# Reworked set-up phase: bias products moved to the Pool engine in place, the transposed projection weight staged in the input buffer, and the set-up jobs on the side PSUM banks regrouped

A Trainium2 kernel in raw Bass, reviewed for correctness before it was run.

## The reference

~~~python
import numpy as np
import jax
import jax.numpy as jnp
def _softmax(x, axis=-1):
    return jax.nn.softmax(x, axis=axis)
def _gelu(x):
    return jax.nn.gelu(x, approximate=True)
def _silu(x):
    return jax.nn.silu(x)
def _sigmoid(x):
    return jax.nn.sigmoid(x)
def _layernorm(x, axis=-1, eps=1e-5):
    m = jnp.mean(x, axis=axis, keepdims=True)
    v = jnp.var(x, axis=axis, keepdims=True)
    return (x - m) / jnp.sqrt(v + eps)
def _scatter_add(tgt, idx, src, axis=0):
    return tgt.at[idx].add(src)
def _segment_sum(src, seg, n):
    return jax.ops.segment_sum(src, seg, n)
kernel_name = 'mk_conv_seq_d1_conv_nchw512_04324b'
def setup_inputs(seed: int = 0):
    np.random.seed(seed)
    _w = jnp.asarray
    def _rec_inputs():
        import jax
        import jax.numpy as jnp
        _gk = jax.random.key(seed)
        x = 7.22e-05 + 1 * jax.random.normal(jax.random.fold_in(_gk, 1), (16, 512, 32, 32), jnp.float32)
        return x
    x = _rec_inputs()
    def _L0_conv_setup():
        import jax, jax.numpy as jnp
        import numpy as np
        B, C, H, W = (16, 512, 32, 32)
        G = 8
        EPS = 1e-05
        key = jax.random.key(seed)
        ks = jax.random.split(key, 6)
        s = 1.0 / np.sqrt(C)
        return {'x': jax.random.normal(ks[0], (B, C, H, W), jnp.float32), 'gamma': jnp.ones((C,), jnp.float32), 'beta': jnp.zeros((C,), jnp.float32), 'wq': jax.random.normal(ks[1], (C, C), jnp.float32) * s, 'bq': jnp.zeros((C,), jnp.float32), 'wk': jax.random.normal(ks[2], (C, C), jnp.float32) * s, 'bk': jnp.zeros((C,), jnp.float32), 'wv': jax.random.normal(ks[3], (C, C), jnp.float32) * s, 'bv': jnp.zeros((C,), jnp.float32), 'wp': jax.random.normal(ks[4], (C, C), jnp.float32) * s, 'bp': jnp.zeros((C,), jnp.float32)}
    _L0_conv_all = _L0_conv_setup()
    _L0_conv_in = {k: v for k, v in _L0_conv_all.items() if k in ('gamma', 'beta', 'wq', 'bq', 'wk', 'bk', 'wv', 'bv', 'wp', 'bp', )}
    del _L0_conv_all
    return {
        "x": x,
        "L0_conv_gamma": _L0_conv_in["gamma"],
        "L0_conv_beta": _L0_conv_in["beta"],
        "L0_conv_wq": _L0_conv_in["wq"],
        "L0_conv_bq": _L0_conv_in["bq"],
        "L0_conv_wk": _L0_conv_in["wk"],
        "L0_conv_bk": _L0_conv_in["bk"],
        "L0_conv_wv": _L0_conv_in["wv"],
        "L0_conv_bv": _L0_conv_in["bv"],
        "L0_conv_wp": _L0_conv_in["wp"],
        "L0_conv_bp": _L0_conv_in["bp"],
    }
def reference(x, L0_conv_gamma, L0_conv_beta, L0_conv_wq, L0_conv_bq, L0_conv_wk, L0_conv_bk, L0_conv_wv, L0_conv_bv, L0_conv_wp, L0_conv_bp):
    import jax
    import jax.numpy as jnp
    def _L0_conv_ref(x, gamma, beta, wq, bq, wk, bk, wv, bv, wp, bp):
        import jax, jax.numpy as jnp
        import numpy as np
        B, C, H, W = (16, 512, 32, 32)
        G = 8
        EPS = 1e-05
        b, c, h, w = x.shape
        n = h * w
        xg = x.reshape(b, G, c // G, n)
        mean = xg.mean(axis=(2, 3), keepdims=True)
        var = xg.var(axis=(2, 3), keepdims=True)
        xn = ((xg - mean) * jax.lax.rsqrt(var + EPS)).reshape(b, c, n)
        xn = xn * gamma[:, None] + beta[:, None]
        q = jnp.einsum('oc,bcn->bon', wq, xn) + bq[:, None]
        k = jnp.einsum('oc,bcn->bon', wk, xn) + bk[:, None]
        v = jnp.einsum('oc,bcn->bon', wv, xn) + bv[:, None]
        scale = 1.0 / c ** 0.5
        attn = jax.nn.softmax(jnp.einsum('bci,bcj->bij', q, k) * scale, axis=-1)
        out = jnp.einsum('bcj,bij->bci', v, attn)
        out = jnp.einsum('oc,bcn->bon', wp, out) + bp[:, None]
        return x + out.reshape(b, c, h, w)
    def _gn(v, G=32, eps=1e-5):
        B_, C_, H_, W_ = v.shape
        g = v.reshape(B_, G, C_ // G, H_, W_)
        m = jnp.mean(g, axis=(2, 3, 4), keepdims=True)
        s = jnp.var(g, axis=(2, 3, 4), keepdims=True)
        return ((g - m) / jnp.sqrt(s + eps)).reshape(v.shape)
    def _ln_c(v, eps=1e-6):
        m = jnp.mean(v, axis=1, keepdims=True)
        s = jnp.var(v, axis=1, keepdims=True)
        return (v - m) / jnp.sqrt(s + eps)
    def _ln_t(v, eps=1e-5):
        m = jnp.mean(v, axis=-1, keepdims=True)
        s = jnp.var(v, axis=-1, keepdims=True)
        return (v - m) / jnp.sqrt(s + eps)
    def _to_tokens(v):
        B_, C_, H_, W_ = v.shape
        return v.reshape(B_, C_, H_ * W_).transpose(0, 2, 1)
    def _from_tokens(t, like):
        B_, C_, H_, W_ = like.shape
        return t.transpose(0, 2, 1).reshape(B_, C_, H_, W_)
    x = _L0_conv_ref(x, L0_conv_gamma, L0_conv_beta, L0_conv_wq, L0_conv_bq, L0_conv_wk, L0_conv_bk, L0_conv_wv, L0_conv_bv, L0_conv_wp, L0_conv_bp)
    return x
_drawn_inputs = setup_inputs
def setup_inputs(seed=0):
    import zlib
    import numpy as np
    out = dict(_drawn_inputs(seed))
    spreads = {'L0_conv_gamma': (1.0, 0.2),
     'L0_conv_beta': (0.0, 0.1),
     'L0_conv_bq': (0.0, 0.8),
     'L0_conv_bk': (0.0, 0.8),
     'L0_conv_bv': (0.0, 0.1),
     'L0_conv_bp': (0.0, 0.1)}
    factors = {}
    for name, (base, spread) in spreads.items():
        noise = np.random.default_rng([zlib.crc32(name.encode()), seed]).standard_normal(out[name].shape)
        drawn = base * np.exp(spread * noise) if base else spread * noise
        out[name] = jnp.asarray(drawn.astype(out[name].dtype))
    for name, factor in factors.items():
        out[name] = (out[name] * factor).astype(out[name].dtype)
    return out
~~~

## The kernel before

This version passed the check below.

~~~python
from contextlib import ExitStack
import concourse.bass as bass
from concourse import mybir
def groupnorm_attention(nc, x, wq, wk, wv, wp_t, vectors, out):
    f32 = mybir.dt.float32
    f32r = mybir.dt.float32r
    ALU = mybir.AluOpType
    ACT = mybir.ActivationFunctionType
    AX = mybir.AxisListType
    P = 128
    B, C, N = x.shape
    GROUPS = 8
    EPS = 1e-5
    CT = C // P
    NT = N // P
    H = 512
    NH = N // H
    GC = C // GROUPS
    SCALE = float(C) ** -0.5
    JT = H // P
    assert NH == 2 and C == H and P % GC == 0
    SETUP_JOBS = 4
    JOBS = CT + NT + NT // 2 + CT
    Y0, S0 = 0, CT
    Z0 = S0 + NT
    V0 = Z0 + NT // 2
    assert JOBS % 2 == 0 and SETUP_JOBS % 2 == 0
    SETUP_SIDE = 4
    SIDE_T = 1
    SIDE_STAT = SIDE_T + 2 * NT
    SIDES = SIDE_STAT + 2
    ctx = ExitStack()
    with ctx:
        def sb(name, shape, dt=f32):
            return ctx.enter_context(nc.sbuf_tensor(name, shape, dt))
        def sem(name):
            return ctx.enter_context(nc.semaphore(name))
        x_in = sb("x_in", [P, CT, N])
        x_res = sb("x_res", [P, 2, N])
        xn_hi, xn_lo = sb("xn_hi", [P, CT, N], f32r), sb("xn_lo", [P, CT, N], f32r)
        yz_hi, yz_lo = sb("yz_hi", [P, CT * N], f32r), sb("yz_lo", [P, CT * N], f32r)
        at_hi, at_lo = sb("at_hi", [P, NT, N], f32r), sb("at_lo", [P, NT, N], f32r)
        m_hi, m_lo = sb("m_hi", [P, CT, C], f32r), sb("m_lo", [P, CT, C], f32r)
        n_hi, n_lo = sb("n_hi", [P, CT, C], f32r), sb("n_lo", [P, CT, C], f32r)
        work = sb("work", [P, 4, N])
        r_part = sb("r_part", [P, N])
        ident = sb("ident", [P, P])
        group_mean = sb("group_mean", [P, P])
        ones_r = sb("ones_r", [P, P], f32r)
        vec = sb("vec", [P, 6, CT])
        gamma, beta, bq, bk, bv, bp = (vec[:, n, :] for n in range(6))
        w_col, u_col = sb("w_col", [P, CT]), sb("u_col", [P, CT])
        r_const = sb("r_const", [P, 1])
        g_col = sb("g_col", [P, CT])
        bqk = sb("bqk", [P, CT])
        stats = sb("stats", [P, CT, NH, 6])
        mean_var = sb("mean_var", [P, CT, 2])
        mean_g, dev, sq, sqv, var_g = (sb(n, [P, CT]) for n in ("mean_g", "dev", "sq", "sqv", "var_g"))
        half_neg, rstd, x_scale, ms, x_shift = (
            sb(n, [P, CT]) for n in ("half_neg", "rstd", "x_scale", "ms", "x_shift"))
        neg_max, row_sum, row_inv = (sb(n, [P, NT]) for n in ("neg_max", "row_sum", "row_inv"))
        y_hi, y_lo = (t[:, :].rearrange("p (c n) -> p c n", c=CT) for t in (yz_hi, yz_lo))
        z_hi, z_lo = (t[:, :].rearrange("p (t c) -> p t c", t=NT) for t in (yz_hi, yz_lo))
        PB = 3
        prob = [work[:, n, :] for n in range(PB)]
        r_row = work[:, PB, :]
        ones = ones_r[:, :].bitcast(f32)
        wk_in, wq_in = (work[:, 2 * n:2 * n + 2, :].rearrange("p a (b c) -> p (a b) c", c=C) for n in range(2))
        wv_in = x_res[:, :, :].rearrange("p a (b c) -> p (a b) c", c=C)
        wp_in = wk_in
        parts_hi, parts_lo = (
            [t[:, 2 * n:2 * n + 2, :].rearrange("p a (b c) -> p (a b) c", c=C) for n in range(4)]
            for t in (at_hi, at_lo))
        WK, WQ, WV, WP = range(4)
        wb_part = [r_part[:, n * C:(n + 1) * C] for n in range(2)]
        acc = [ctx.enter_context(nc.psum_tensor(f"acc{n}", [P, N], f32)) for n in range(2)]
        side = ctx.enter_context(nc.psum_tensor("side", [P, NH, H], f32))
        vec_loaded = sem("vec_loaded")
        wk_loaded, wq_loaded = ([sem(f"{w}{k}_loaded") for k in range(CT)] for w in ("wk", "wq"))
        wv_loaded, wp_loaded = sem("wv_loaded"), sem("wp_loaded")
        x_loaded = [sem(f"x_loaded{n}") for n in range(CT)]
        res_loaded = [sem(f"res_loaded{n}") for n in range(2)]
        out_stored = [sem(f"out_stored{n}") for n in range(2)]
        consts_ready = sem("consts_ready")
        ident_zeroed = sem("ident_zeroed")
        setup_ready = sem("setup_ready")
        group_mean_zeroed = sem("group_mean_zeroed")
        wb_part_ready = sem("wb_part_ready")
        vectors_ready = sem("vectors_ready")
        qk_hi_ready, qk_lo_ready = sem("qk_hi_ready"), sem("qk_lo_ready")
        vp_hi_ready, vp_lo_ready = sem("vp_hi_ready"), sem("vp_lo_ready")
        acc_filled, acc_hi_ready, acc_drained = sem("acc_filled"), sem("acc_hi_ready"), sem("acc_drained")
        side_filled, side_hi_ready, side_drained = sem("side_filled"), sem("side_hi_ready"), sem("side_drained")
        exp_ready, inv_ready, prob_ready = sem("exp_ready"), sem("inv_ready"), sem("prob_ready")
        stats_ready, mean_ready = sem("stats_ready"), sem("mean_ready")
        norm_step, rstd_ready = sem("norm_step"), sem("rstd_ready")
        xn_ready, xn_hi_ready, xn_lo_ready = sem("xn_ready"), sem("xn_hi_ready"), sem("xn_lo_ready")
        x_used = sem("x_used")
        r_hi_ready, r_lo_ready = sem("r_hi_ready"), sem("r_lo_ready")
        gates = sem("gates")
        NORM_STEPS = 6
        block = ctx.enter_context(nc.Block())
        def images(eng, image):
            with eng.Fori(0, B - 1) as b:
                image(b, True)
            image(B - 1, False)
        @block.sync
        def _(sp):
            weight = lambda w: w.rearrange("(t p) c -> p t c", p=P)
            for k in range(CT):
                sp.dma_start(wk_in[:, k, :], wk[k * P:(k + 1) * P, :]).then_inc(wk_loaded[k], 16)
                sp.dma_start(wq_in[:, k, :], wq[k * P:(k + 1) * P, :]).then_inc(wq_loaded[k], 16)
                if k == 0:
                    sp.dma_start(vec[:, :, :], vectors.rearrange("p (n c) -> p n c", n=6)).then_inc(vec_loaded, 16)
            def load_x(b):
                for c in range(CT):
                    sp.dma_start(x_in[:, c, :], x[b, c * P:(c + 1) * P, :]).then_inc(x_loaded[c], 16)
            load_x(0)
            sp.dma_start(wv_in, weight(wv)).then_inc(wv_loaded, 16)
            sp.wait_ge(qk_lo_ready, 2 * CT)
            sp.wait_ge(wb_part_ready, CT)
            sp.dma_start(wp_in, weight(wp_t)).then_inc(wp_loaded, 16)
            sp.wait_ge(vp_lo_ready, 1)
            def load_res(b, c):
                sp.dma_start(x_res[:, c % 2, :], x[b, c * P:(c + 1) * P, :]).then_inc(res_loaded[c % 2], 16)
            def image(b, more):
                if more:
                    sp.wait_ge(x_used, CT * b + CT)
                    load_x(b + 1)
                for c in range(CT):
                    sp.wait_ge(acc_drained, SETUP_JOBS + JOBS * b + V0 + c + 1)
                    sp.dma_start(out[b, c * P:(c + 1) * P, :], x_res[:, c % 2, :]).then_inc(out_stored[c % 2], 16)
                    if c + 2 < CT:
                        sp.wait_ge(out_stored[c % 2], 16 * (CT // 2) * b + 16 * (c // 2 + 1))
                        load_res(b, c + 2)
                for c in range(2):
                    sp.wait_ge(out_stored[c], 16 * (CT // 2) * b + 16 * (CT // 2))
                    if more:
                        load_res(b + 1, c)
            for c in range(2):
                load_res(0, c)
            images(sp, image)
        @block.gpsimd
        def _(pool):
            pool.memset(ident[:, :], 0.0).then_inc(ident_zeroed, 1)
            pool.memset(ones, 1.0).then_inc(consts_ready, 1)
            pool.memset(half_neg[:, :], -0.5).then_inc(ident_zeroed, 1)
            pool.wait_ge(ident_zeroed, 1)
            pool.affine_select(out=ident[:, :], in_=ident[:, :], compare_op=ALU.not_equal, fill=1.0,
                               base=0, pattern=[[-1, P]], channel_multiplier=1).then_inc(consts_ready, 1)
            pool.wait_ge(ident_zeroed, 2)
            def rsqrt(n, var_drained):
                pool.wait_ge(side_drained, var_drained)
                pool.tensor_tensor(rstd[:, :], var_g[:, :], half_neg[:, :], ALU.pow).then_inc(rstd_ready, 1)
            rsqrt(0, 3)
            with pool.Fori(0, B - 1) as b:
                rsqrt(b + 1, SETUP_SIDE + SIDES * b + SIDES)
        @block.tensor
        def _(pe):
            def claim(job):
                if not isinstance(job, int) or job >= 2:
                    pe.wait_ge(acc_drained, job - 1)
            def passes(k_hi, k_lo, streams):
                return ([(k_hi, s, 0) for s in range(streams)] + [(k_hi, s, 1) for s in range(streams)]
                        + [(k_lo, s, 0) for s in range(streams)])
            def rows_job(job, slot, l_hi, l_lo, r_hi, r_lo, before=None, between=None):
                claim(job)
                K = len(l_hi)
                for k in range(K):
                    if before is not None:
                        before(k)
                    for n, (l, h, part) in enumerate(passes(l_hi[k], l_lo[k], NH)):
                        r = (r_hi, r_lo)[part][k]
                        last = pe.matmul(acc[slot][:, h * H:(h + 1) * H], l, r[:, h * H:(h + 1) * H],
                                         start=(k == 0 and n < NH), stop=(k == K - 1 and n >= 2 * NH))
                    if k == K - 1:
                        last.then_inc(acc_filled, 1)
                    if between is not None:
                        between(k)
            def tiles_job(job, slot, tiles, l_hi, l_lo, r_hi, r_lo, before=None, between=None):
                claim(job)
                for n, t in enumerate(tiles):
                    for k in range(CT):
                        if before is not None and n == 0:
                            before(k)
                        cols = slice(t * P, (t + 1) * P)
                        for m, (l, _, part) in enumerate(passes(l_hi[:, k, cols], l_lo[:, k, cols], 1)):
                            last = pe.matmul(acc[slot][:, n * H:(n + 1) * H], l, (r_hi, r_lo)[part][:, k, :],
                                             start=(k == 0 and m == 0), stop=(k == CT - 1 and m == 2))
                    if n == len(tiles) - 1:
                        last.then_inc(acc_filled, 1)
                    if between is not None:
                        between(n)
            def group_sum(bank, job, values):
                if not isinstance(job, int) or job >= 2:
                    pe.wait_ge(side_drained, job - 1)
                pe.matmul(side[:, bank, 0:CT], group_mean[:, :], values, start=True, stop=True).then_inc(side_filled, 1)
            def group_sum_mean(nb, job, bank=0):
                pe.wait_ge(mean_ready, CT * nb + CT)
                group_sum(bank, job, mean_var[:, :, 0])
            def group_sum_var(nb, job, bank=1):
                pe.wait_ge(norm_step, NORM_STEPS * nb + 3)
                group_sum(bank, job, sqv[:, :])
            def sum_part(to, n):
                pe.wait_ge(wb_part_ready, CT * n + CT)
                for c in range(CT):
                    last = pe.matmul(to[:, c:c + 1], wb_part[n % 2][:, c * P:(c + 1) * P], ones[:, 0:1],
                                     start=True, stop=True)
                return last
            def qk_ready(k):
                pe.wait_ge(qk_lo_ready, 2 * k + 2)
            for n in range(2):
                tiles_job(n, n % 2, (2 * n, 2 * n + 1), parts_hi[WK], parts_lo[WK], parts_hi[WQ], parts_lo[WQ],
                          before=qk_ready if n == 0 else None)
            pe.wait_ge(consts_ready, 2)
            pe.wait_ge(setup_ready, P // GC + 1)
            group_sum_mean(0, 0, bank=1)
            sum_part(side[:, 0, 0:CT], 0)
            sum_part(side[:, 0, CT:2 * CT], 1)
            pe.matmul(side[:, 0, 2 * CT:3 * CT], ones, bqk[:, :], start=True, stop=True).then_inc(side_filled, 1)
            pe.wait_ge(vp_lo_ready, 2)
            tiles_job(2, 0, (0, 1), parts_hi[WV], parts_lo[WV], parts_hi[WP], parts_lo[WP],
                      between=lambda n: group_sum_var(0, 2, bank=1) if n == 0 else None)
            tiles_job(3, 1, (2, 3), parts_hi[WV], parts_lo[WV], parts_hi[WP], parts_lo[WP])
            sum_part(side[:, 0, 0:CT], 2).then_inc(side_filled, 1)
            def image(b, more):
                job = SETUP_JOBS + JOBS * b
                sjob = SETUP_SIDE + SIDES * b
                def transposes(i, h):
                    n = SIDE_T + 2 * i + h
                    if h == 0:
                        pe.wait_ge(prob_ready, NT * b + i + 1)
                    pe.wait_ge(side_drained, sjob + (1 if i == 0 else n - 1))
                    for t in range(JT):
                        j = h * JT + t
                        last = pe.transpose(side[:, h, t * P:(t + 1) * P], prob[i % PB][:, j * P:(j + 1) * P], ident[:, :])
                    last.then_inc(side_filled, 1)
                for c in range(CT):
                    cols = slice(c * P, (c + 1) * P)
                    def chunk_ready(k):
                        pe.wait_ge(xn_lo_ready, CT * b + k + 1)
                    rows_job(job + Y0 + c, c % 2, [m_hi[:, k, cols] for k in range(CT)],
                             [m_lo[:, k, cols] for k in range(CT)],
                             [xn_hi[:, k, :] for k in range(CT)], [xn_lo[:, k, :] for k in range(CT)],
                             before=chunk_ready if c == 0 else None)
                    if c == 1:
                        pe.wait_ge(r_lo_ready, b + 1)
                        pe.wait_ge(side_drained, sjob)
                        for h in range(NH):
                            for m, part in enumerate((at_hi, at_lo)):
                                last = pe.matmul(side[:, h, :], ones_r[:, :], part[:, 0, h * H:(h + 1) * H],
                                                 start=(m == 0), stop=(m == 1))
                        last.then_inc(side_filled, 1)
                for i in range(NT):
                    cols = slice(i * P, (i + 1) * P)
                    def y_ready(k):
                        pe.wait_ge(acc_drained, job + Y0 + k + 1)
                    def turn(k):
                        if i >= 2 and k % 2 == 1:
                            transposes(i - 2, k // 2)
                    rows_job(job + S0 + i, i % 2, [xn_hi[:, k, cols] for k in range(CT)],
                             [xn_lo[:, k, cols] for k in range(CT)],
                             [y_hi[:, k, :] for k in range(CT)], [y_lo[:, k, :] for k in range(CT)],
                             before=y_ready if i == 0 else None, between=turn)
                for z in range(NT // 2):
                    def turn(n):
                        if z < 2:
                            transposes(NT - 2 + z, n)
                    tiles_job(job + Z0 + z, z % 2, (2 * z, 2 * z + 1), xn_hi, xn_lo, n_hi, n_lo, between=turn)
                for c in range(CT):
                    cols = slice(c * P, (c + 1) * P)
                    def z_ready(k):
                        if k == 0:
                            pe.wait_ge(side_drained, sjob + SIDE_STAT)
                        if k % 2 == 0:
                            pe.wait_ge(acc_drained, job + Z0 + k // 2 + 1)
                    def sums(k):
                        if more and k == 5 and c == 0:
                            group_sum_mean(b + 1, sjob + SIDE_STAT)
                        if more and k == 5 and c == 1:
                            group_sum_var(b + 1, sjob + SIDE_STAT + 1)
                    rows_job(job + V0 + c, c % 2, [z_hi[:, k, cols] for k in range(NT)],
                             [z_lo[:, k, cols] for k in range(NT)],
                             [at_hi[:, k, :] for k in range(NT)], [at_lo[:, k, :] for k in range(NT)],
                             before=z_ready if c == 0 else None, between=sums)
            images(pe, image)
        @block.scalar
        def _(act):
            def acc_hi(job, slot, dst, bias=None):
                act.wait_ge(acc_filled, job + 1)
                if bias is None:
                    ins = act.activation(dst, acc[slot][:, :], ACT.Copy)
                else:
                    ins = act.activation(dst, acc[slot][:, :], ACT.Identity, bias=bias)
                ins.then_inc(acc_hi_ready, 1)
            def normalise(nb):
                for c in range(CT):
                    act.wait_ge(xn_ready, CT * nb + c + 1)
                    if c == 0 and not (isinstance(nb, int) and nb == 0):
                        act.wait_ge(acc_filled, SETUP_JOBS + JOBS * nb - JOBS + V0)
                    act.activation(xn_hi[:, c, :], x_in[:, c, :], ACT.Copy).then_inc(xn_hi_ready, 1)
            def split_r(nb):
                act.wait_ge(x_used, CT * nb + CT)
                act.wait_ge(acc_filled, SETUP_JOBS + JOBS * nb)
                act.activation(at_hi[:, 0, :], r_part[:, :], ACT.Copy).then_inc(r_hi_ready, 1)
            for k in range(CT):
                act.wait_ge(wk_loaded[k], 16)
                act.activation(parts_hi[WK][:, k, :], wk_in[:, k, :], ACT.Copy).then_inc(qk_hi_ready, 1)
                act.wait_ge(wq_loaded[k], 16)
                act.activation(parts_hi[WQ][:, k, :], wq_in[:, k, :], ACT.Copy).then_inc(qk_hi_ready, 1)
            acc_hi(0, 0, m_hi[:, 0:2, :].rearrange("p a c -> p (a c)"))
            act.wait_ge(wv_loaded, 16)
            act.activation(parts_hi[WV], wv_in, ACT.Copy).then_inc(vp_hi_ready, 1)
            acc_hi(1, 1, m_hi[:, 2:4, :].rearrange("p a c -> p (a c)"))
            act.wait_ge(wp_loaded, 16)
            act.activation(parts_hi[WP], wp_in, ACT.Copy).then_inc(vp_hi_ready, 1)
            acc_hi(2, 0, n_hi[:, 0:2, :].rearrange("p a c -> p (a c)"))
            acc_hi(3, 1, n_hi[:, 2:4, :].rearrange("p a c -> p (a c)"))
            normalise(0)
            split_r(0)
            def image(b, more):
                job = SETUP_JOBS + JOBS * b
                sjob = SETUP_SIDE + SIDES * b
                def turned_hi(i, h):
                    act.wait_ge(side_filled, sjob + SIDE_T + 2 * i + h + 1)
                    act.activation(at_hi[:, h * JT:(h + 1) * JT, i * P:(i + 1) * P],
                                   side[:, h, :].rearrange("p (t n) -> p t n", t=JT), ACT.Copy).then_inc(side_hi_ready, 1)
                for c in range(CT):
                    acc_hi(job + Y0 + c, c % 2, y_hi[:, c, :], bias=u_col[:, c:c + 1])
                for n in range(NT + NT // 2):
                    if 2 <= n < NT + 2:
                        turned_hi(n - 2, 0)
                        turned_hi(n - 2, 1)
                    if n < NT:
                        act.wait_ge(acc_drained, job + S0 + n + 1)
                        act.activation(prob[n % PB], prob[n % PB], ACT.Exp, bias=neg_max[:, n:n + 1], scale=-1.0,
                                       accum_out=row_sum[:, n:n + 1]).then_inc(exp_ready, 1)
                    else:
                        z = n - NT
                        acc_hi(job + Z0 + z, z % 2, yz_hi[:, 2 * z * C:(2 * z + 2) * C])
                if more:
                    normalise(b + 1)
                    split_r(b + 1)
            images(act, image)
        @block.vector
        def _(dve):
            def low(lo, src, hi):
                return dve.tensor_tensor(lo, src, hi.bitcast(f32), ALU.subtract)
            SETUP_HI, HIS = SETUP_JOBS, CT + NT // 2
            def acc_lo(his, slot, lo, hi):
                dve.wait_ge(acc_hi_ready, his)
                dve.tensor_tensor(lo, acc[slot][:, :], hi.bitcast(f32), ALU.subtract).then_inc(acc_drained, 1)
            def gate(semaphore, value):
                dve.wait_ge(semaphore, value)
                dve.sem_inc(gates, 1)
            def channel_stats(nb, c):
                dve.wait_ge(x_loaded[c], 16 * nb + 16)
                for h in range(NH):
                    dve.bn_stats(stats[:, c, h, :], x_in[:, c, h * H:(h + 1) * H]).then_inc(stats_ready, 1)
                gate(stats_ready, NH * (CT * nb + c + 1))
                dve.bn_aggr(mean_var[:, c, :], stats[:, c, :, :].rearrange("p h s -> p (h s)")).then_inc(mean_ready, 1)
            def group_mean_in(nb, filled, bank=0):
                dve.wait_ge(side_filled, filled)
                dve.wait_ge(mean_ready, CT * nb + CT)
                dve.tensor_copy(mean_g[:, :], side[:, bank, 0:CT]).then_inc(norm_step, 1)
                dve.tensor_tensor(dev[:, :], mean_var[:, :, 0], side[:, bank, 0:CT], ALU.subtract).then_inc(side_drained, 1)
                dve.wait_ge(side_drained, filled)
                dve.tensor_tensor(sq[:, :], dev[:, :], dev[:, :], ALU.mult).then_inc(norm_step, 1)
                dve.wait_ge(norm_step, NORM_STEPS * nb + 2)
                dve.tensor_tensor(sqv[:, :], sq[:, :], mean_var[:, :, 1], ALU.add).then_inc(norm_step, 1)
            def group_var_in(nb, filled, bank=1):
                dve.wait_ge(side_filled, filled)
                dve.tensor_scalar(var_g[:, :], side[:, bank, 0:CT], EPS, None, ALU.add).then_inc(side_drained, 1)
                dve.wait_ge(rstd_ready, nb + 1)
                dve.tensor_tensor(x_scale[:, :], rstd[:, :], gamma, ALU.mult).then_inc(norm_step, 1)
                dve.wait_ge(norm_step, NORM_STEPS * nb + 4)
                dve.tensor_tensor(ms[:, :], mean_g[:, :], x_scale[:, :], ALU.mult).then_inc(norm_step, 1)
                dve.wait_ge(norm_step, NORM_STEPS * nb + 5)
                dve.tensor_tensor(x_shift[:, :], beta, ms[:, :], ALU.subtract).then_inc(norm_step, 1)
                dve.wait_ge(norm_step, NORM_STEPS * nb + 6)
            def normalise(c):
                dve.tensor_scalar(x_in[:, c, :], x_in[:, c, :], x_scale[:, c:c + 1], x_shift[:, c:c + 1],
                                  ALU.mult, ALU.add).then_inc(xn_ready, 1)
            def split_xn(nb, c):
                dve.wait_ge(xn_hi_ready, CT * nb + c + 1)
                dve.tensor_tensor(xn_lo[:, c, :], x_in[:, c, :], xn_hi[:, c, :].bitcast(f32),
                                  ALU.subtract).then_inc(xn_lo_ready, 1)
            def add_r(nb, c):
                if c == 0:
                    dve.tensor_scalar(r_part[:, :], x_in[:, c, :], w_col[:, c:c + 1], None, ALU.mult).then_inc(x_used, 1)
                else:
                    dve.wait_ge(x_used, CT * nb + c)
                    dve.scalar_tensor_tensor(r_part[:, :], x_in[:, c, :], w_col[:, c:c + 1], r_part[:, :],
                                             ALU.mult, ALU.add).then_inc(x_used, 1)
            def split_r(nb):
                dve.wait_ge(r_hi_ready, nb + 1)
                dve.tensor_tensor(at_lo[:, 0, :], r_part[:, :], at_hi[:, 0, :].bitcast(f32),
                                  ALU.subtract).then_inc(r_lo_ready, 1)
            dve.memset(group_mean[:, :], 0.0).then_inc(group_mean_zeroed, 1)
            dve.wait_ge(group_mean_zeroed, 1)
            for g in range(P // GC):
                rows = slice(g * GC, (g + 1) * GC)
                dve.memset(group_mean[rows, rows], 1.0 / GC).then_inc(setup_ready, 1)
            dve.wait_ge(vec_loaded, 16)
            dve.tensor_tensor(bqk[:, :], bq, bk, ALU.mult).then_inc(setup_ready, 1)
            def times_bias(n, w, bias):
                part = wb_part[n % 2]
                dve.tensor_scalar(part, w[:, 0, :], bias[:, 0:1], None, ALU.mult).then_inc(wb_part_ready, 1)
                for k in range(1, CT):
                    dve.wait_ge(wb_part_ready, CT * n + k)
                    dve.scalar_tensor_tensor(part, w[:, k, :], bias[:, k:k + 1], part, ALU.mult, ALU.add).then_inc(wb_part_ready, 1)
            for k in range(CT):
                for n, (w, src) in enumerate(((WK, wk_in), (WQ, wq_in))):
                    dve.wait_ge(qk_hi_ready, 2 * k + n + 1)
                    low(parts_lo[w][:, k, :], src[:, k, :], parts_hi[w][:, k, :]).then_inc(qk_lo_ready, 1)
            channel_stats(0, 0)
            times_bias(0, wk_in, bq)
            channel_stats(0, 1)
            times_bias(1, wq_in, bk)
            acc_lo(1, 0, m_lo[:, 0:2, :].rearrange("p a c -> p (a c)"), m_hi[:, 0:2, :].rearrange("p a c -> p (a c)"))
            channel_stats(0, 2)
            channel_stats(0, 3)
            dve.wait_ge(vp_hi_ready, 1)
            low(parts_lo[WV], wv_in, parts_hi[WV]).then_inc(vp_lo_ready, 1)
            acc_lo(2, 1, m_lo[:, 2:4, :].rearrange("p a c -> p (a c)"), m_hi[:, 2:4, :].rearrange("p a c -> p (a c)"))
            group_mean_in(0, 1, bank=1)
            dve.wait_ge(side_filled, 2)
            dve.tensor_copy(w_col[:, :], side[:, 0, 0:CT]).then_inc(vectors_ready, 1)
            dve.tensor_copy(u_col[:, :], side[:, 0, CT:2 * CT]).then_inc(vectors_ready, 1)
            dve.reduce_sum(r_const[:, :], side[:, 0, 2 * CT:3 * CT], AX.X).then_inc(side_drained, 1)
            dve.wait_ge(vp_hi_ready, 2)
            low(parts_lo[WP], wp_in, parts_hi[WP]).then_inc(vp_lo_ready, 1)
            times_bias(2, wp_in, bv)
            group_var_in(0, 3, bank=1)
            dve.wait_ge(vectors_ready, 2)
            normalise(0)
            normalise(1)
            for c in range(CT):
                split_xn(0, c)
                if c + 2 < CT:
                    normalise(c + 2)
                if c == 1:
                    acc_lo(3, 0, n_lo[:, 0:2, :].rearrange("p a c -> p (a c)"),
                           n_hi[:, 0:2, :].rearrange("p a c -> p (a c)"))
            acc_lo(4, 1, n_lo[:, 2:4, :].rearrange("p a c -> p (a c)"), n_hi[:, 2:4, :].rearrange("p a c -> p (a c)"))
            dve.wait_ge(side_filled, SETUP_SIDE)
            dve.tensor_tensor(g_col[:, :], side[:, 0, 0:CT], bp, ALU.add).then_inc(side_drained, 1)
            for c in range(CT):
                add_r(0, c)
            split_r(0)
            def image(b, more):
                job = SETUP_JOBS + JOBS * b
                sjob = SETUP_SIDE + SIDES * b
                his = SETUP_HI + HIS * b
                def turned_lo(i, h):
                    dve.wait_ge(side_hi_ready, 2 * NT * b + 2 * i + h + 1)
                    at = (slice(None), slice(h * JT, (h + 1) * JT), slice(i * P, (i + 1) * P))
                    dve.tensor_tensor(at_lo[at], side[:, h, :].rearrange("p (t n) -> p t n", t=JT),
                                      at_hi[at].bitcast(f32), ALU.subtract).then_inc(side_drained, 1)
                def scores(i):
                    gate(acc_filled, job + S0 + i + 1)
                    dve.tensor_tensor_reduce(out=prob[i % PB], in0=acc[i % 2][:, :], in1=r_row, scale=-SCALE,
                                             scalar=3.0e38, op0=ALU.add, op1=ALU.min,
                                             accum_out=neg_max[:, i:i + 1]).then_inc(acc_drained, 1)
                def normalise_rows(i):
                    dve.wait_ge(exp_ready, NT * b + i + 1)
                    dve.reciprocal(row_inv[:, i:i + 1], row_sum[:, i:i + 1]).then_inc(inv_ready, 1)
                    dve.wait_ge(inv_ready, NT * b + i + 1)
                    dve.tensor_scalar(prob[i % PB], prob[i % PB], row_inv[:, i:i + 1], None,
                                      ALU.mult).then_inc(prob_ready, 1)
                def output(c):
                    dve.wait_ge(acc_filled, job + V0 + c + 1)
                    dve.wait_ge(res_loaded[c % 2], 16 * (CT // 2) * b + 16 * (c // 2 + 1))
                    dve.scalar_tensor_tensor(x_res[:, c % 2, :], acc[c % 2][:, :], g_col[:, c:c + 1], x_res[:, c % 2, :],
                                             ALU.add, ALU.add).then_inc(acc_drained, 1)
                for c in range(CT):
                    dve.wait_ge(acc_hi_ready, his + c + 1)
                    dve.scalar_tensor_tensor(y_lo[:, c, :], acc[c % 2][:, :], u_col[:, c:c + 1],
                                             y_hi[:, c, :].bitcast(f32), ALU.add, ALU.subtract).then_inc(acc_drained, 1)
                    if c == 1:
                        dve.wait_ge(side_filled, sjob + 1)
                        dve.tensor_scalar(r_row, side[:, :, :].rearrange("p h n -> p (h n)"), r_const[:, :], None,
                                          ALU.add).then_inc(side_drained, 1)
                dve.wait_ge(side_drained, sjob + 1)
                for n in range(NT + NT // 2):
                    if 2 <= n < NT + 2:
                        turned_lo(n - 2, 0)
                    if n < NT:
                        scores(n)
                    if 2 <= n < NT + 2:
                        turned_lo(n - 2, 1)
                    if n < NT:
                        normalise_rows(n)
                    else:
                        z = n - NT
                        cols = slice(2 * z * C, (2 * z + 2) * C)
                        acc_lo(his + CT + z + 1, z % 2, yz_lo[:, cols], yz_hi[:, cols])
                        if more and z >= 2:
                            for c in range(2 * z - 4, 2 * z - 2):
                                channel_stats(b + 1, c)
                if more:
                    group_mean_in(b + 1, sjob + SIDE_STAT + 1)
                output(0)
                if more:
                    group_var_in(b + 1, sjob + SIDE_STAT + 2)
                    normalise(0)
                    normalise(1)
                    for c in range(CT):
                        split_xn(b + 1, c)
                        add_r(b + 1, c)
                        if c + 2 < CT:
                            normalise(c + 2)
                        if c == 1:
                            output(1)
                else:
                    output(1)
                output(2)
                output(3)
                if more:
                    split_r(b + 1)
            images(dve, image)
def kernel(x, L0_conv_gamma, L0_conv_beta, L0_conv_wq, L0_conv_bq, L0_conv_wk, L0_conv_bk, L0_conv_wv, L0_conv_bv,
           L0_conv_wp, L0_conv_bp):
    import numpy as np
    import concourse.bacc as bacc
    from concourse.bass_utils import run_bass_kernel_spmd
    x = np.asarray(x)
    b, c, h, w = x.shape
    vectors = np.stack([np.asarray(v) for v in (L0_conv_gamma, L0_conv_beta, L0_conv_bq, L0_conv_bk, L0_conv_bv, L0_conv_bp)])
    vectors = vectors.reshape(6, c // 128, 128).transpose(2, 0, 1).reshape(128, -1)
    arrays = {
        "x": x.reshape(b, c, h * w),
        "wq": np.asarray(L0_conv_wq),
        "wk": np.asarray(L0_conv_wk),
        "wv": np.asarray(L0_conv_wv),
        "wp_t": np.asarray(L0_conv_wp).T,
        "vectors": vectors,
    }
    arrays = {name: np.ascontiguousarray(a) for name, a in arrays.items()}
    nc = bacc.Bacc("TRN2", target_bir_lowering=False, num_devices=1)
    args = [nc.dram_tensor(name, a.shape, mybir.dt.from_np(a.dtype), kind="ExternalInput").ap()
            for name, a in arrays.items()]
    out = nc.dram_tensor("out", (b, c, h * w), mybir.dt.from_np(x.dtype), kind="ExternalOutput").ap()
    groupnorm_attention(nc, *args, out)
    results = run_bass_kernel_spmd(nc, [arrays], core_ids=[0])
    return results.results[0]["out"].reshape(b, c, h, w)
~~~

## The change

The change shortens set-up before the first image. The three weight-times-bias sums leave VectorE for GpSimd, which forms the four products in the weight staging buffers and adds them as a tree. The projection weight lands in the upper half of `x_in`, so its load no longer waits for the staging buffers to come free. TensorE runs the four weight-product jobs back to back with the group statistics slotted into the last one. All bias column sums then go through one side job, so `SETUP_SIDE` drops to 3.

~~~diff
--- before.py
+++ after.py
@@ -24,9 +24,9 @@
     Y0, S0 = 0, CT
     Z0 = S0 + NT
     V0 = Z0 + NT // 2
     assert JOBS % 2 == 0 and SETUP_JOBS % 2 == 0
-    SETUP_SIDE = 4
+    SETUP_SIDE = 3
     SIDE_T = 1
     SIDE_STAT = SIDE_T + 2 * NT
     SIDES = SIDE_STAT + 2
     ctx = ExitStack()
@@ -66,14 +66,16 @@
         r_row = work[:, PB, :]
         ones = ones_r[:, :].bitcast(f32)
         wk_in, wq_in = (work[:, 2 * n:2 * n + 2, :].rearrange("p a (b c) -> p (a b) c", c=C) for n in range(2))
         wv_in = x_res[:, :, :].rearrange("p a (b c) -> p (a b) c", c=C)
-        wp_in = wk_in
+        wp_in = x_in[:, 2:4, :].rearrange("p a (b c) -> p (a b) c", c=C)
         parts_hi, parts_lo = (
             [t[:, 2 * n:2 * n + 2, :].rearrange("p a (b c) -> p (a b) c", c=C) for n in range(4)]
             for t in (at_hi, at_lo))
         WK, WQ, WV, WP = range(4)
-        wb_part = [r_part[:, n * C:(n + 1) * C] for n in range(2)]
+        wb_terms = [[wk_in[:, k, :] for k in range(CT)], [wq_in[:, k, :] for k in range(CT)],
+                    [wk_in[:, 1, :], wk_in[:, 2, :], wk_in[:, 3, :], wq_in[:, 1, :]]]
+        WB_STEPS = 7
         acc = [ctx.enter_context(nc.psum_tensor(f"acc{n}", [P, N], f32)) for n in range(2)]
         side = ctx.enter_context(nc.psum_tensor("side", [P, NH, H], f32))
         vec_loaded = sem("vec_loaded")
         wk_loaded, wq_loaded = ([sem(f"{w}{k}_loaded") for k in range(CT)] for w in ("wk", "wq"))
@@ -84,9 +86,9 @@
         consts_ready = sem("consts_ready")
         ident_zeroed = sem("ident_zeroed")
         setup_ready = sem("setup_ready")
         group_mean_zeroed = sem("group_mean_zeroed")
-        wb_part_ready = sem("wb_part_ready")
+        wb_step = sem("wb_step")
         vectors_ready = sem("vectors_ready")
         qk_hi_ready, qk_lo_ready = sem("qk_hi_ready"), sem("qk_lo_ready")
         vp_hi_ready, vp_lo_ready = sem("vp_hi_ready"), sem("vp_lo_ready")
         acc_filled, acc_hi_ready, acc_drained = sem("acc_filled"), sem("acc_hi_ready"), sem("acc_drained")
@@ -111,17 +113,17 @@
                 sp.dma_start(wk_in[:, k, :], wk[k * P:(k + 1) * P, :]).then_inc(wk_loaded[k], 16)
                 sp.dma_start(wq_in[:, k, :], wq[k * P:(k + 1) * P, :]).then_inc(wq_loaded[k], 16)
                 if k == 0:
                     sp.dma_start(vec[:, :, :], vectors.rearrange("p (n c) -> p n c", n=6)).then_inc(vec_loaded, 16)
-            def load_x(b):
-                for c in range(CT):
+            def load_x(b, tiles=range(CT)):
+                for c in tiles:
                     sp.dma_start(x_in[:, c, :], x[b, c * P:(c + 1) * P, :]).then_inc(x_loaded[c], 16)
-            load_x(0)
             sp.dma_start(wv_in, weight(wv)).then_inc(wv_loaded, 16)
-            sp.wait_ge(qk_lo_ready, 2 * CT)
-            sp.wait_ge(wb_part_ready, CT)
             sp.dma_start(wp_in, weight(wp_t)).then_inc(wp_loaded, 16)
-            sp.wait_ge(vp_lo_ready, 1)
+            load_x(0, range(0, 2))
+            sp.wait_ge(vp_lo_ready, 2)
+            sp.wait_ge(wb_step, 2 * WB_STEPS + CT)
+            load_x(0, range(2, CT))
             def load_res(b, c):
                 sp.dma_start(x_res[:, c % 2, :], x[b, c * P:(c + 1) * P, :]).then_inc(res_loaded[c % 2], 16)
             def image(b, more):
                 if more:
@@ -151,9 +153,28 @@
             pool.wait_ge(ident_zeroed, 2)
             def rsqrt(n, var_drained):
                 pool.wait_ge(side_drained, var_drained)
                 pool.tensor_tensor(rstd[:, :], var_g[:, :], half_neg[:, :], ALU.pow).then_inc(rstd_ready, 1)
-            rsqrt(0, 3)
+            def times_bias(n, w, bias):
+                terms = wb_terms[n]
+                for k in range(CT):
+                    if n < 2:
+                        pool.wait_ge(qk_lo_ready, 2 * k + n + 1)
+                    elif k == 0:
+                        pool.wait_ge(wp_loaded, 16)
+                    pool.tensor_scalar(terms[k], w[:, k, :], bias[:, k:k + 1], 0.0, ALU.mult, ALU.add).then_inc(wb_step, 1)
+                pool.wait_ge(wb_step, WB_STEPS * n + 4)
+                pool.tensor_tensor(terms[0], terms[0], terms[1], ALU.add).then_inc(wb_step, 1)
+                pool.wait_ge(wb_step, WB_STEPS * n + 5)
+                pool.tensor_tensor(terms[2], terms[2], terms[3], ALU.add).then_inc(wb_step, 1)
+                pool.wait_ge(wb_step, WB_STEPS * n + 6)
+                pool.tensor_tensor(terms[0], terms[0], terms[2], ALU.add).then_inc(wb_step, 1)
+                pool.wait_ge(wb_step, WB_STEPS * n + 7)
+            pool.wait_ge(vec_loaded, 16)
+            times_bias(0, wk_in, bq)
+            times_bias(1, wq_in, bk)
+            times_bias(2, wp_in, bv)
+            rsqrt(0, 2)
             with pool.Fori(0, B - 1) as b:
                 rsqrt(b + 1, SETUP_SIDE + SIDES * b + SIDES)
         @block.tensor
         def _(pe):
@@ -201,29 +222,28 @@
             def group_sum_var(nb, job, bank=1):
                 pe.wait_ge(norm_step, NORM_STEPS * nb + 3)
                 group_sum(bank, job, sqv[:, :])
             def sum_part(to, n):
-                pe.wait_ge(wb_part_ready, CT * n + CT)
-                for c in range(CT):
-                    last = pe.matmul(to[:, c:c + 1], wb_part[n % 2][:, c * P:(c + 1) * P], ones[:, 0:1],
+                pe.wait_ge(wb_step, WB_STEPS * (n + 1))
+                for c in range(CT):
+                    last = pe.matmul(to[:, c:c + 1], wb_terms[n][0][:, c * P:(c + 1) * P], ones[:, 0:1],
                                      start=True, stop=True)
                 return last
             def qk_ready(k):
                 pe.wait_ge(qk_lo_ready, 2 * k + 2)
             for n in range(2):
                 tiles_job(n, n % 2, (2 * n, 2 * n + 1), parts_hi[WK], parts_lo[WK], parts_hi[WQ], parts_lo[WQ],
                           before=qk_ready if n == 0 else None)
+            pe.wait_ge(vp_lo_ready, 2)
+            tiles_job(2, 0, (0, 1), parts_hi[WV], parts_lo[WV], parts_hi[WP], parts_lo[WP])
+            pe.wait_ge(setup_ready, P // GC + 1)
+            tiles_job(3, 1, (2, 3), parts_hi[WV], parts_lo[WV], parts_hi[WP], parts_lo[WP],
+                      between=lambda n: group_sum_mean(0, 0) if n == 0 else group_sum_var(0, 1))
             pe.wait_ge(consts_ready, 2)
-            pe.wait_ge(setup_ready, P // GC + 1)
-            group_sum_mean(0, 0, bank=1)
-            sum_part(side[:, 0, 0:CT], 0)
-            sum_part(side[:, 0, CT:2 * CT], 1)
-            pe.matmul(side[:, 0, 2 * CT:3 * CT], ones, bqk[:, :], start=True, stop=True).then_inc(side_filled, 1)
-            pe.wait_ge(vp_lo_ready, 2)
-            tiles_job(2, 0, (0, 1), parts_hi[WV], parts_lo[WV], parts_hi[WP], parts_lo[WP],
-                      between=lambda n: group_sum_var(0, 2, bank=1) if n == 0 else None)
-            tiles_job(3, 1, (2, 3), parts_hi[WV], parts_lo[WV], parts_hi[WP], parts_lo[WP])
-            sum_part(side[:, 0, 0:CT], 2).then_inc(side_filled, 1)
+            pe.wait_ge(side_drained, 1)
+            for n in range(3):
+                sum_part(side[:, 0, n * CT:(n + 1) * CT], n)
+            pe.matmul(side[:, 0, 3 * CT:4 * CT], ones, bqk[:, :], start=True, stop=True).then_inc(side_filled, 1)
             def image(b, more):
                 job = SETUP_JOBS + JOBS * b
                 sjob = SETUP_SIDE + SIDES * b
                 def transposes(i, h):
@@ -352,8 +372,12 @@
                 dve.tensor_tensor(lo, acc[slot][:, :], hi.bitcast(f32), ALU.subtract).then_inc(acc_drained, 1)
             def gate(semaphore, value):
                 dve.wait_ge(semaphore, value)
                 dve.sem_inc(gates, 1)
+            def setup_lo(n):
+                lo, hi = ((m_lo, m_hi), (n_lo, n_hi))[n // 2]
+                rows = slice(2 * (n % 2), 2 * (n % 2) + 2)
+                acc_lo(n + 1, n % 2, lo[:, rows, :].rearrange("p a c -> p (a c)"), hi[:, rows, :].rearrange("p a c -> p (a c)"))
             def channel_stats(nb, c):
                 dve.wait_ge(x_loaded[c], 16 * nb + 16)
                 for h in range(NH):
                     dve.bn_stats(stats[:, c, h, :], x_in[:, c, h * H:(h + 1) * H]).then_inc(stats_ready, 1)
@@ -402,50 +426,37 @@
                 rows = slice(g * GC, (g + 1) * GC)
                 dve.memset(group_mean[rows, rows], 1.0 / GC).then_inc(setup_ready, 1)
             dve.wait_ge(vec_loaded, 16)
             dve.tensor_tensor(bqk[:, :], bq, bk, ALU.mult).then_inc(setup_ready, 1)
-            def times_bias(n, w, bias):
-                part = wb_part[n % 2]
-                dve.tensor_scalar(part, w[:, 0, :], bias[:, 0:1], None, ALU.mult).then_inc(wb_part_ready, 1)
-                for k in range(1, CT):
-                    dve.wait_ge(wb_part_ready, CT * n + k)
-                    dve.scalar_tensor_tensor(part, w[:, k, :], bias[:, k:k + 1], part, ALU.mult, ALU.add).then_inc(wb_part_ready, 1)
             for k in range(CT):
                 for n, (w, src) in enumerate(((WK, wk_in), (WQ, wq_in))):
                     dve.wait_ge(qk_hi_ready, 2 * k + n + 1)
                     low(parts_lo[w][:, k, :], src[:, k, :], parts_hi[w][:, k, :]).then_inc(qk_lo_ready, 1)
-            channel_stats(0, 0)
-            times_bias(0, wk_in, bq)
-            channel_stats(0, 1)
-            times_bias(1, wq_in, bk)
-            acc_lo(1, 0, m_lo[:, 0:2, :].rearrange("p a c -> p (a c)"), m_hi[:, 0:2, :].rearrange("p a c -> p (a c)"))
-            channel_stats(0, 2)
-            channel_stats(0, 3)
             dve.wait_ge(vp_hi_ready, 1)
             low(parts_lo[WV], wv_in, parts_hi[WV]).then_inc(vp_lo_ready, 1)
-            acc_lo(2, 1, m_lo[:, 2:4, :].rearrange("p a c -> p (a c)"), m_hi[:, 2:4, :].rearrange("p a c -> p (a c)"))
-            group_mean_in(0, 1, bank=1)
-            dve.wait_ge(side_filled, 2)
-            dve.tensor_copy(w_col[:, :], side[:, 0, 0:CT]).then_inc(vectors_ready, 1)
-            dve.tensor_copy(u_col[:, :], side[:, 0, CT:2 * CT]).then_inc(vectors_ready, 1)
-            dve.reduce_sum(r_const[:, :], side[:, 0, 2 * CT:3 * CT], AX.X).then_inc(side_drained, 1)
+            setup_lo(0)
             dve.wait_ge(vp_hi_ready, 2)
             low(parts_lo[WP], wp_in, parts_hi[WP]).then_inc(vp_lo_ready, 1)
-            times_bias(2, wp_in, bv)
-            group_var_in(0, 3, bank=1)
-            dve.wait_ge(vectors_ready, 2)
+            channel_stats(0, 0)
+            setup_lo(1)
+            for c in range(1, CT):
+                channel_stats(0, c)
+            setup_lo(2)
+            group_mean_in(0, 1)
+            group_var_in(0, 2)
             normalise(0)
             normalise(1)
+            setup_lo(3)
             for c in range(CT):
                 split_xn(0, c)
                 if c + 2 < CT:
                     normalise(c + 2)
-                if c == 1:
-                    acc_lo(3, 0, n_lo[:, 0:2, :].rearrange("p a c -> p (a c)"),
-                           n_hi[:, 0:2, :].rearrange("p a c -> p (a c)"))
-            acc_lo(4, 1, n_lo[:, 2:4, :].rearrange("p a c -> p (a c)"), n_hi[:, 2:4, :].rearrange("p a c -> p (a c)"))
             dve.wait_ge(side_filled, SETUP_SIDE)
-            dve.tensor_tensor(g_col[:, :], side[:, 0, 0:CT], bp, ALU.add).then_inc(side_drained, 1)
+            dve.tensor_copy(w_col[:, :], side[:, 0, 0:CT]).then_inc(vectors_ready, 1)
+            dve.tensor_copy(u_col[:, :], side[:, 0, CT:2 * CT]).then_inc(vectors_ready, 1)
+            dve.tensor_tensor(g_col[:, :], side[:, 0, 2 * CT:3 * CT], bp, ALU.add).then_inc(vectors_ready, 1)
+            dve.reduce_sum(r_const[:, :], side[:, 0, 3 * CT:4 * CT], AX.X).then_inc(side_drained, 1)
+            dve.wait_ge(vectors_ready, 3)
             for c in range(CT):
                 add_r(0, c)
             split_r(0)
             def image(b, more):
~~~

## The check

The check is the build for the chip, then a run in the instruction-level simulator with its race detector on. The run must end, and the outputs must be finite and agree with the reference within bounds. The ways it can end:

A. it passes
B. a data race: two accesses to the same memory (SBUF, PSUM or DRAM) that nothing orders, a PSUM bank conflict among them
C. a semaphore race: a wait that different increments can meet, or an increment or clear that is not ordered with a wait and can change what the wait sees
D. deadlock or hang: instructions wait on each other for ever, whether the build finds the cycle, the simulator stops, or the run times out
E. NaN or inf turns up in an output or on the way
F. wrong values: finite, but they differ from the reference by more than the check allows
G. a read of memory that was never written or still holds another tile's data, or an access out of bounds
H. the build refuses the kernel: no space, an operand or instruction that the hardware rules do not allow, or a check of the builder such as low-precision accumulation
I. the chip stops the program with an error

## The review, before the run

**Pool sums in place (highest risk).**
- `times_bias(0/1)` overwrites `wk_in[k]` and `wq_in[k]`. VectorE increments `qk_lo_ready` in the order wk0, wq0, wk1, wq1, and so on. The wait `2 * k + n + 1` therefore means exactly that this chunk's `low` has read it. ScalarE's earlier read is ordered through `qk_hi_ready`.
- `wb_step` is raised by Pool alone, seven times per sum: 1–7, 8–14, 15–21. Waits at +4, +5, +6 and +7 separate every dependent pair, so no Pool instruction reads another core's unfinished output.
- Sum 2 reuses `wk_in[1..3]` and `wq_in[1]`. Results 0 and 1 live in `wk_in[0]` and `wq_in[0]`, so nothing live is overwritten. The waits for 7 and 14 close the old reads.
- TensorE reads `wb_terms[n][0]` after `WB_STEPS * (n + 1)`, that is 7, 14 and 21. Pool may still be writing sum 2 at that time, but to disjoint chunks.
- `vec` is covered by `pool.wait_ge(vec_loaded, 16)`.

**`wp_in` inside `x_in[:, 2:4]`.** Three engines read it.
- ScalarE's read is ordered by `vp_hi_ready` 2 into VectorE.
- VectorE's read is ordered by `vp_lo_ready` 2.
- Pool's four products are complete at `wb_step` 18.
- SP waits for `vp_lo_ready` 2 and `2 * WB_STEPS + CT` = 18 before `load_x(0, range(2, CT))`. The same `vp_lo_ready` wait frees `x_res` from `wv_in`.

**Staging reused as `prob` and `r_row`.** All Pool writes and TensorE reads precede `side_filled` 3. VectorE waits for that before any score is written.

**Side jobs.**
- Fills are mean 1, var 2, bias bundle 3. Drains are `dev` 1, `var_g` 2, `reduce_sum` 3. Pool's `rsqrt(0, 2)` matches.
- The mean uses bank 0 and the variance bank 1. The bundle rewrites bank 0 only after `norm_step` 3 (already waited for by `group_sum_var`) and `side_drained` 1, so both mean reads are over. VectorE may read bank 1 meanwhile, which is a different bank.
- Columns 0–15 of bank 0 are all written. Each column write uses `start=True`, which clears written-bits but not data, as in the earlier version.
- In image 0, `sjob` is 3. The r-row matmul waits for `side_drained` 3 and `r_lo_ready` 1. The loop still adds 1 + 16 + 2 = 19 per image.

**Late column vectors (least trusted place).** `u_col` is now written after normalisation, so `xn_ready` no longer orders it for ScalarE.
- ScalarE runs `split_r(0)` before its first biased `acc_hi`. That waits for `x_used` 4, which `add_r` raises only after `vectors_ready` 3. This is ordered.
- `w_col` and `g_col` are covered by the same wait.
- `r_const` is signalled by `side_drained` 3. TensorE waits for it before `side_filled` 4, and VectorE waits for that before using `r_const`.

**Deadlock.**
- Job 1 needs no later VectorE work, so ScalarE reaches WP and `vp_lo_ready` 2 follows.
- That, with Pool's step 18, releases x chunks 2 and 3, then `mean_ready` 4.
- TensorE stalls for `mean_ready` inside job 3. VectorE needs only job 2 (`setup_lo(2)`) before `group_mean_in`, so no cycle forms.
- `group_sum_var` needs `norm_step` 3, which needs only `side_filled` 1. `setup_lo(3)` comes after job 3's `acc_filled` increment, which precedes the variance wait.
- Pool's `rsqrt` depends on nothing behind it.

**Accumulators.** `setup_lo(n)` passes `n + 1`, slot `n % 2` and the correct m/n halves. Drains 1–4 satisfy `claim(2)` to `claim(5)`.

**Overlays.** `at_hi[:, 0]` is overwritten only after `acc_filled` 4.

**Numerics.** The sums remain fp32 with a tree order, and w, u, g and r_const keep their earlier meaning.

**Build.** Pool `tensor_scalar` with one pointer scalar and the immediate 0.0, all in SBUF fp32, looks legal. This is a new instruction form on Pool, as is `tensor_tensor` with `ALU.add`.

Chances: A 89, B 4, C 1, D 1, E 0.5, F 1.5, G 1, H 1.5, I 0.5.

Forecast: A

## The result

The version passed the check.

## Why

The version passed, and each risky reuse can be closed by a line of the code. Every slip below is not run.

**In-place products.** Pool overwrites `wk_in[k]` and `wq_in[k]`, the sources VectorE subtracts from. VectorE raises `qk_lo_ready` alone, in the order wk0, wq0, wk1, wq1. `pool.wait_ge(qk_lo_ready, 2 * k + n + 1)` gives 1, 3, 5, 7 for wk and 2, 4, 6, 8 for wq. Without the `n`, the last wq product could overwrite a chunk VectorE was still to read; the first three would still be covered, because Pool has already waited for 7 in the first sum.

**Chained Pool steps.** Pool alone raises `wb_step`, and the waits at +4, +5, +6 and +7 separate each dependent pair. The Trainium skill page "GPSIMD Engine Reference" says consecutive Pool instructions are no barrier between the Q7 cores, and recommends a semaphore wait where one core reads another's output. These elementwise steps stay within each partition, so the page's case does not arise among them; the result tiles are also read by TensorE, which waits for `WB_STEPS * (n + 1)`.

**Storage for the third sum.** It takes `wk_in[1..3]` and `wq_in[1]`. Results 0 and 1 stay in `wk_in[0]` and `wq_in[0]`, which TensorE has still to read: its column sums wait for `side_drained` 1, which needs x chunks 2 and 3 and so Pool step 18. Listing either of those chunks would have overwritten a result before TensorE read it.

**`wp_in` inside `x_in`.** ScalarE, VectorE and Pool all read it. `sp.wait_ge(vp_lo_ready, 2)` covers the first two, since VectorE first waits for `vp_hi_ready` 2. `sp.wait_ge(wb_step, 2 * WB_STEPS + CT)` is 18, the point at which all four Pool products are done. Waiting for only 14 would let x chunks 2 and 3 land on a weight still being read.

**Side banks.** The mean sum uses bank 0 and the variance sum bank 1. The bias bundle rewrites bank 0 after `pe.wait_ge(side_drained, 1)`, which covers `dev`. The `mean_g` copy is covered by `norm_step` 3, already waited for in `group_sum_var`. Set-up makes three fills and three drains, matching `SETUP_SIDE = 3`, and `rsqrt(0, 2)` matches the `var_g` drain. Leaving 4 there would have made VectorE's `side_filled` wait unreachable.

**Late `u_col`.** ScalarE uses it as a bias in the first Y jobs. Its `split_r(0)` comes earlier in program order and waits for `x_used` 4, which VectorE raises only after `dve.wait_ge(vectors_ready, 3)`. `w_col` and `g_col` sit behind the same wait. `r_const` is carried by `side_drained` 3, the r-row matmuls and `side_filled` 4.

**Constants.** `pe.wait_ge(consts_ready, 2)` now stands after job 3. It still precedes the first use of `ones`. The group sums need `group_mean`, which `setup_ready` 3 covers, and that wait also covers `bqk`.

**No cycle.** TensorE waits for `mean_ready` inside job 3. The loads of the last two x chunks behind that count wait at SP for `vp_lo_ready` 2 and Pool step 18, and their statistics stand after `setup_lo(1)`, which needs job 1; none of these needs job 3. VectorE reaches `group_mean_in` after `setup_lo(2)`, which needs job 2 and ScalarE's copy of it, not job 3. `setup_lo(3)` needs the whole of job 3, and stands after both group steps.

The evidence is one pass before the change and one after it. It does not show which waits the race detector would have missed if removed, how close the values were to the bounds, or whether set-up became shorter.

## On a chip

The pass shows order and values in the simulator, not time. The skill page "SBUF — State Buffer" says Pool instructions that read SBUF contend for a shared port with VectorE instructions that have two SBUF inputs, so the new Pool sums may block or be blocked by VectorE's splits on a chip. No chip run is shown.

## The review in hindsight

The forecast was right. The deciding step was to list every reader of each reused buffer and match it to a count. It found three readers of `wp_in` and two waits that cover them: "`vp_lo_ready` 2 and `2 * WB_STEPS + CT` = 18".

Its choice of the least trusted place was also sound. Moving `u_col` after normalisation removed the old order through `xn_ready`. The review found the replacement in ScalarE's `split_r(0)` and `x_used` 4 instead of assuming one existed.

One moved wait is missing. `pe.wait_ge(consts_ready, 2)` went from before the first group sum to after job 3, and the review does not say that the group sums do without `ones`. It is safe because they use `group_mean`, which `setup_ready` covers.

## What to carry to other kernels

When a staging buffer is placed inside another live buffer, list every engine that reads it and find, for each reader, a wait that covers it ahead of the next load. When a small vector is produced later than before, look for each consumer that relied on the old order and trace its new one through real counts. When the number of jobs on a counted semaphore changes, recompute the base constant and every literal count, as with `SETUP_SIDE` and `rsqrt(0, 2)` here.
